# A change to a kernel

A Trainium2 kernel in raw Bass. Each change is traced through the code before it is run; then its result is given, and at the end why.

## The inputs

From the reference program:

~~~python
kernel_name = 'mk_adj_preln_d1_adj_r2_8a8af9'
_drawn_inputs = setup_inputs
def setup_inputs(seed: int=0):
    np.random.seed(seed)
    _w = jnp.asarray
    def _rec_inputs():
        import jax
        import jax.numpy as jnp
        _gk = jax.random.key(seed)
        x = -0.000929 + 1 * jax.random.normal(jax.random.fold_in(_gk, 1), (4096, 128), jnp.float32)
        _w = (1.0 + jnp.arange(4096, dtype=jnp.float32)) ** (-0.5)
        _w = _w / _w.mean()
        _pij = jnp.clip(0.00390625 * _w[:, None] * _w[None, :], 0.0, 1.0)
        _a = jax.random.uniform(jax.random.fold_in(_gk, 2), (4096, 4096)) < _pij
        _af = _a.astype(jnp.float32)
        _af = _af * jax.random.uniform(jax.random.fold_in(_gk, 3), (4096, 4096), jnp.float32, 0.05, 1)
        adj = _af
        return (x, adj)
    x, adj = _rec_inputs()
    def _L0_gnn_setup():
        import jax, jax.numpy as jnp
        import numpy as np
        N = 4096
        F_IN = 128
        F_OUT = 128
        ALPHA = 0.2
        NEG_INF = -9000000000000000.0
        def _signed_adj(key, n, p=0.002):
            r = jax.random.uniform(key, (n, n), dtype=jnp.float32)
            return jnp.where(r < p, 1.0, jnp.where(r > 1.0 - p, -1.0, 0.0)).astype(jnp.float32)
        key = jax.random.key(seed)
        k_h, k_na, k_ea, k_w, k_a = jax.random.split(key, 5)
        h = jax.random.normal(k_h, (N, F_IN), dtype=jnp.float32)
        node_adj = _signed_adj(k_na, N)
        edge_adj = _signed_adj(k_ea, N)
        lim_w = 1.414 * np.sqrt(6.0 / (F_IN + F_OUT))
        W = jax.random.uniform(k_w, (F_IN, F_OUT), dtype=jnp.float32, minval=-lim_w, maxval=lim_w)
        lim_a = 1.414 * np.sqrt(6.0 / (2 * F_OUT + 1))
        a = jax.random.uniform(k_a, (2 * F_OUT, 1), dtype=jnp.float32, minval=-lim_a, maxval=lim_a)
        return {'h': h, 'node_adj': node_adj, 'edge_adj': edge_adj, 'W': W, 'a': a}
    _L0_gnn_all = _L0_gnn_setup()
    _L0_gnn_in = {k: v for k, v in _L0_gnn_all.items() if k in ('W', 'a')}
    del _L0_gnn_all
    return {'x': x, 'adj': adj, 'L0_gnn_W': _L0_gnn_in['W'], 'L0_gnn_a': _L0_gnn_in['a']}
def setup_inputs(seed=0):
    import zlib
    import numpy as np
    out = dict(_drawn_inputs(seed))
    spreads = {}
    factors = {}
    for name, (base, spread) in spreads.items():
        noise = np.random.default_rng([zlib.crc32(name.encode()), seed]).standard_normal(out[name].shape)
        drawn = base * np.exp(spread * noise) if base else spread * noise
        out[name] = jnp.asarray(drawn.astype(out[name].dtype))
    for name, factor in factors.items():
        out[name] = (out[name] * factor).astype(out[name].dtype)
    return out
~~~

## The kernel

This version passes the check below. Parts that the changes do not touch are left out, as marked.

~~~python
import numpy as np
import concourse.bass as bass
from concourse import mybir
from contextlib import ExitStack
P = 128
FP32 = mybir.dt.float32
FP32R = mybir.dt.float32r
BF16 = mybir.dt.bfloat16
INT32 = mybir.dt.int32
ALU = mybir.AluOpType
ACT = mybir.ActivationFunctionType
AX = mybir.AxisListType
EPS = 1e-5
# ... lines 14 to 66 stand in the diff
    class S:
        x_sb = sb("x_sb", [P, T, F])
        hw = sb("hw", [P, T, F])
        uv = sb("uv", [P, T, 2])
        ident = sb("ident", [P, P])
        ones = sb("ones", [P, P])
        flag = sb("flag", [P, 1], INT32)
    return S
def main_path(nc, S, x, adj, W, a, out):
# ... lines 76 to 85 stand in the diff
    x_sb, hw, uv, ident, ones = S.x_sb, S.hw, S.uv, S.ident, S.ones
    with ExitStack() as ctx:
        def sb(name, shape, dt=FP32):
            return ctx.enter_context(nc.sbuf_tensor(name, shape, dt))
        def sem(name):
            return ctx.enter_context(nc.semaphore(name))
        W_aug = sb("W_aug", [P, F + 2])
        W_T = sb("W_T", [P, F])
        a_sb = sb("a_sb", [P, 2])
        stats = sb("stats", [P, T, 6])
        mv = sb("mv", [P, T, 2])
        var_eps = sb("var_eps", [P, T])
        std = sb("std", [P, T])
        rstd0 = sb("rstd0", [P, T])
        newton = sb("newton", [P, T])
# ... lines 101 to 131 stand in the diff
        const_ready = sem("const_ready")
        wT_done = sem("wT_done")
        wT_copied = sem("wT_copied")
# ... lines 135 to 140 left out
        hT_copied = sem("hT_copied")
        hw_done = sem("hw_done")
        hw_copied = sem("hw_copied")
# ... lines 144 to 188 stand in the diff
            nc.gpsimd.memset(ones[:, :], 1.0).then_inc(const_ready, 1)
# ... lines 190 to 216 stand in the diff
        @block.scalar
        def _(act):
            act.dma_start(W_aug[:, 0:F], W[:, :]).then_inc(w_loaded, 16)
            for c in range(2):
                act.dma_start(a_sb[:, c:c + 1], a[c * F:(c + 1) * F, :]).then_inc(w_loaded, 16)
            act.wait_ge(wT_done, 1)
            nc.scalar.activation(W_T[:, :], ps[:, 0, 0:F], ACT.Copy).then_inc(wT_copied, 1)
            act.wait_ge(wa_done, 1)
            nc.scalar.activation(W_aug[:, F:F + 2], ps[:, 1, 0:2], ACT.Copy).then_inc(wa_copied, 1)
            act.wait_ge(var_ready, 1)
            nc.scalar.activation(std[:, :], var_eps[:, :], ACT.Sqrt).then_inc(std_ready, 1)
            for g in range(NG):
                act.wait_ge(hT_done, g + 1)
# ... lines 230 to 278 stand in the diff
            nc.tensor.matmul(ps[:, 1, 0:2], W_T[:, :], a_sb[:, :], start=True, stop=True).then_inc(wa_done, 1)
            pe.wait_ge(wa_copied, 1)
            def project(g):
# ... lines 282 to 284 left out
                for k in range(GRP):
                    b = 4 + 2 * (g % 2) + k // 2
                    o = 256 * (k % 2)
                    mm = nc.tensor.matmul(ps[:, b, o:o + F + 2], hT[:, g % 2, k * P:(k + 1) * P], W_aug[:, :],
                                          start=True, stop=True)
                mm.then_inc(hw_done, 1)
            for g in range(NG):
                pe.wait_ge(xn_ready, g + 1)
# ... lines 293 to 369 stand in the diff
            def link(ins, step=None):
                if step is None:
                    steps[0] += 1
# ... lines 373 to 380 stand in the diff
                for t in range(g * XG, (g + 1) * XG):
                    last = nc.vector.bn_stats(stats[:, t, :], x_sb[:, t, :])
            link(last)
            for t in range(T):
                last = nc.vector.bn_aggr(mv[:, t, :], stats[:, t, :])
            link(last)
            nc.vector.tensor_scalar(var_eps[:, :], mv[:, :, 1], EPS, None, ALU.add).then_inc(var_ready, 1)
            v.wait_ge(std_ready, 1)
            link(nc.vector.reciprocal(rstd0[:, :], std[:, :]))
            link(nc.vector.tensor_tensor(newton[:, :], rstd0[:, :], rstd0[:, :], ALU.mult))
            link(nc.vector.tensor_tensor(newton[:, :], newton[:, :], var_eps[:, :], ALU.mult))
            link(nc.vector.tensor_scalar(newton[:, :], newton[:, :], -0.5, 1.5, ALU.mult, ALU.add))
# ... lines 393 to 399 stand in the diff
                v.wait_ge(hw_done, g + 1)
                b = 4 + 2 * (g % 2)
                src = ps[:, b:b + 2, :].rearrange("p b (h c) -> p (b h) c", h=2)
                nc.vector.tensor_copy(hw[:, g * GRP:(g + 1) * GRP, :], src[:, :, 0:F])
                nc.vector.tensor_copy(uv[:, g * GRP:(g + 1) * GRP, :], src[:, :, F:F + 2]).then_inc(hw_copied, 1)
            v.wait_ge(hw_copied, NG)
            rest = uv[:, :, 0]
            for k in range(3):
                part = cols[:, :, U_COLS.start + k]
                copied = nc.vector.tensor_copy(part, rest)
                if k < 2:
                    link(copied)
                    link(nc.vector.tensor_tensor(u_rest[:, k, :], rest, part, ALU.subtract))
# ... lines 413 to 516 stand in the diff
            link(nc.vector.tensor_reduce(verdict[:, 0:1], check[:, 0, :], AX.X, ALU.max))
            nc.vector.tensor_tensor(verdict[:, 2:3], verdict[:, 0:1], verdict[:, 1:2], ALU.max).then_inc(row_bad, 1)
            v.wait_ge(all_bad, 1)
            link(nc.vector.tensor_copy(S.flag[:, :], verdict[:, 3:4]))
def general_path(nc, S, adj, out):
    N = adj.shape[0]
    T, F = S.hw.shape[1], S.hw.shape[2]
    BIG = 2.0 ** 53
    GRP = 4
    NG = T // GRP
    hw, uv, x_sb, ident, ones = S.hw, S.uv, S.x_sb, S.ident, S.ones
    out_rows = out.rearrange("(t p) f -> p t f", p=P)
    adj_rows = adj.rearrange("(t p) n -> p t n", p=P)
    with ExitStack() as ctx:
        def sb(name, shape, dt=FP32):
            return ctx.enter_context(nc.sbuf_tensor(name, shape, dt))
        def sem(name):
            return ctx.enter_context(nc.semaphore(name))
        bcast = sb("bcast", [P, 2, N])
        row = sb("row", [P, N])
# ... lines 537 to 546 left out
        gps = ctx.enter_context(nc.psum_tensor("gps", [P, 8, 512], FP32))
# ... lines 548 to 565 left out
        def _(sp):
            with sp.If(flagged(sp)):
                with sp.Fori(0, T) as i:
                    sp.wait_ge(g_rowused, i + 1)
                    sp.dma_start(row[:, :], adj_rows[:, bass.ds(i, 1), :].rearrange("p a n -> p (a n)")).then_inc(g_row, 16)
                with sp.Fori(0, T) as i:
                    sp.wait_ge(g_rowused, i + 1 + T)
                    sp.dma_start(row[:, :], adj_rows[:, bass.ds(i, 1), :].rearrange("p a n -> p (a n)")).then_inc(g_row, 16)
                    sp.wait_ge(g_out, i + 1)
                    sp.dma_start(out_rows[:, bass.ds(i, 1), :], out_t[:, :].rearrange("p (a f) -> p a f", a=1)).then_inc(g_stored, 16)
                sp.wait_ge(g_stored, 16 * T)
        @block.scalar
        def _(act):
            with act.If(flagged(act)):
                with act.Fori(0, T) as i:
                    act.wait_ge(g_t, i + 1)
                    nc.scalar.activation(prob[:, :], t1[:, :], ACT.Exp, bias=stat[:, 1:2], scale=-BIG,
                                         accum_out=stat[:, 2:3]).then_inc(g_p, 1)
# ... lines 584 to 588 left out
        def _(pe):
            with pe.If(flagged(pe)):
                for r in range(2):
                    with pe.Fori(0, T) as i:
                        pe.wait_ge(g_diag, i + 1 + r * T)
                        for c in range(2):
                            mm = nc.tensor.matmul(gps[:, c, 0:P], ones[:, :], diag[:, c, :], start=True, stop=True)
                        mm.then_inc(g_bc, 1)
                with pe.Fori(0, T) as i:
                    pe.wait_ge(g_q, i + 1)
                    for g in range(NG):
                        if g >= 4:
                            pe.wait_ge(g_qTc, i * NG + g - 3)
                        for k in range(GRP):
                            b = g * GRP + k
                            tr = nc.tensor.transpose(gps[:, g % 4, k * P:(k + 1) * P], t2[:, b * P:(b + 1) * P], ident[:, :])
# ... lines 605 to 662 left out
def build(nc, x, adj, W, a, out):
    N, F = x.shape
    with ExitStack() as ctx:
        S = shared_tensors(nc, ctx, N // P, F)
# ... lines 667 to 669 left out
def kernel(**inputs):
# ... lines 671 to 674 left out
    for name in _INS:
        arr = np.ascontiguousarray(inputs[name])
        arrays[f"in_{name}"] = arr
        args.append(nc.dram_tensor(f"in_{name}", arr.shape, mybir.dt.from_np(arr.dtype), kind="ExternalInput").ap())
# ... lines 679 to 682 left out
~~~

## The check

Each version is built for the chip and then run in the instruction-level simulator with its race detector on. The run must end, and the outputs must be finite and agree with the reference within bounds. A version can fail by a data race, a semaphore race, a deadlock, NaN or inf, wrong values, a read of memory that it has not written, or a refusal by the build. The simulator fills memory that was never written with NaN and refuses most reads of bytes that still belong to an earlier tile. The race detector takes semaphore waits and drains, with what follows from them, as order. Queue order serves between TensorE's matmuls and transposes, except in the row-tile case below; on another engine it does not order a compute instruction's write after an earlier compute instruction's read, whatever the distance. It also counts as data races, when nothing orders them, two engines on one PSUM bank and 32-partition quadrant, reads included; two matmuls from different row tiles of one tiling mode into one bank and quadrant; and two Pool instructions in which different Q7 cores both read or both write the same 16 partitions, the cores being counted from each operand's start partition. A wait on an engine's compute instruction covers its earlier compute instructions. Most reads of SBUF or PSUM bytes last written under another tensor's name are refused, padding included.

## Change 1, to the kernel above

~~~diff
--- before.py
+++ after.py
@@ -14,53 +14,57 @@
 ALPHA = 0.2
 Z_LOW, Z_HIGH = 1e-18, 1e30
 SCORE_HIGH = 70.0
-CB = 8
+QT, CB = 4, 2
+LOADED, MASKS, TRANSPOSED, EVACUATED, RESULTS = 12, 4, 2, 4, 2
+AHEAD = 2
+OUTPUT_AFTER = 6
 F_COLS, U_COLS, ONE_COL, N_COLS = slice(0, 3), slice(3, 6), 6, 7
-class Group:
-    def __init__(self, phase, q0, pairs, low, blocks):
-        self.phase, self.q0, self.pairs, self.low = phase, q0, pairs, low
-        self.first = 0 if phase == 1 else low // CB
-        self.C = blocks // CB - self.first
-        self.gaps = {}
-        self.positions = [(h, self.first + c) for h in range(2) for c in range(self.C)]
-    def product(self, c):
-        return self.phase == 2 or c < self.low // CB
-    def transposed_slot(self, pos):
-        return pos % 3
-    def evacuated_slot(self, pos):
-        return pos % {4: 4, 3: 3, 2: 4, 1: 2}[self.C]
-    def act_masks(self):
-        if self.phase == 1:
-            return [p for p, (h, c) in enumerate(self.positions) if self.product(c)]
-        return [p for p in range(2 * self.C) if p % 2 == 0]
+MASKED, PRODUCT, OUTPUT = "masked", "product", "output"
+class Item:
+    def __init__(self, kind, visit, columns=None, pos=None):
+        self.kind, self.visit, self.columns, self.pos = kind, visit, columns, pos
+class Visit:
+    def __init__(self, number, phase, q, columns, known):
+        self.number, self.phase, self.q = number, phase, q
+        if phase == 2:
+            self.items = [Item(PRODUCT, self, c) for c in range(known, columns)]
+        else:
+            newest = QT // CB
+            masked = [Item(MASKED, self, c) for c in range(known, columns)]
+            old = [Item(PRODUCT, self, c) for c in range(max(known - newest, 0))]
+            key = lambda items, shift: [((k + shift) / len(items), it) for k, it in enumerate(items)]
+            mixed = sorted(key(masked, 0.0) + key(old, 0.5), key=lambda e: e[0])
+            self.items = [it for _, it in mixed] + [Item(PRODUCT, self, c) for c in range(max(known - newest, 0), known)]
+        for pos, it in enumerate(self.items):
+            it.pos = pos
+        self.chunks = len(self.items)
+        products = [it for it in self.items if it.kind == PRODUCT]
+        self.first_product, self.last_product = (products[0], products[-1]) if products else (None, None)
 def schedule(T):
-    blocks = T
-    bounds = [(0, 5, 0), (5, 4, 8), (9, 4, 16), (13, 3, 24)]
-    groups = [Group(phase, q0, pairs, low, blocks) for phase in (1, 2) for q0, pairs, low in bounds]
-    n = tile = masks = pair = 0
-    loads = [0] * (2 * blocks // CB)
-    for g in groups:
-        g.n0, g.tile0, g.masks0, g.pair0, g.loads0 = n, tile, masks, pair, list(loads)
-        n += g.pairs * 2 * g.C
-        tile += 2 * g.pairs
-        masks += g.pairs * len(g.act_masks())
-        pair += g.pairs
-        for s in range(2 * g.C):
-            loads[s] += g.pairs
-    for name, slot_of, far in (("load_gap", lambda g, p: p, 8), ("transposed_gap", Group.transposed_slot, 3),
-                               ("evacuated_gap", Group.evacuated_slot, 4)):
-        last = {}
-        for g in groups:
-            gaps = [far] * (2 * g.C)
-            for i in range(g.pairs):
-                for p in range(2 * g.C):
-                    n = g.n0 + i * 2 * g.C + p
-                    s = slot_of(g, p)
-                    if s in last:
-                        gaps[p] = min(gaps[p], n - last[s])
-                    last[s] = n
-            g.gaps[name] = gaps
-    return groups
+    quads, per_quad, columns = T // QT, QT // CB, T // CB
+    order = [(1, q) for q in range(quads)] + [(2, 0)] + [(2, q) for q in range(quads - 1, 0, -1)]
+    visits = [Visit(v, phase, q, columns, q * per_quad) for v, (phase, q) in enumerate(order)]
+    items, outputs, chunks = [], [], 0
+    for visit in visits:
+        for it in visit.items:
+            items.append(it)
+            chunks += 1
+            if outputs and chunks == outputs[0][0]:
+                items.append(Item(OUTPUT, outputs.pop(0)[1]))
+        visit.chunks_done = chunks
+        if visit.phase == 2:
+            outputs.append((chunks + OUTPUT_AFTER, visit))
+    items += [Item(OUTPUT, visit) for _, visit in outputs]
+    chunk = mask = product = outputs_done = 0
+    for n, it in enumerate(items):
+        it.n, it.chunk, it.mask, it.product = n, chunk, mask, product
+        if it.kind == OUTPUT:
+            it.number = outputs_done
+            outputs_done += 1
+        chunk += it.kind != OUTPUT
+        mask += it.kind == MASKED
+        product += it.kind == PRODUCT
+    return visits, items
 def shared_tensors(nc, ctx, T, F):
     def sb(name, shape, dt=FP32):
         return ctx.enter_context(nc.sbuf_tensor(name, shape, dt))
@@ -76,10 +80,12 @@
     N, F = x.shape
     T = N // P
     CW = CB * P
+    QW = QT * P
+    CHUNK = CB * QW
     GRP = 4
     NG = T // GRP
     XG = 8
-    groups = schedule(T)
+    visits, items = schedule(T)
     x_rows = x.rearrange("(t p) f -> p t f", p=P)
     out_rows = out.rearrange("(t p) f -> p t f", p=P)
     adj_rows = adj.rearrange("(t p) n -> p t n", p=P)
@@ -101,31 +107,38 @@
         rstd = sb("rstd", [P, T])
         hT = sb("hT", [P, 2, GRP * P])
         u_rest = sb("u_rest", [P, 2, T])
-        loaded_rows = sb("loaded_rows", [P, 2 * T // CB, CW])
-        high = sb("high", [P, 4, CW], FP32R)
-        low = sb("low", [P, 4, CW], FP32R)
-        mask = sb("mask", [P, 4, CW], BF16)
-        scratch = sb("scratch", [P, 2, CW], BF16)
+        ident_bf = sb("ident_bf", [P, P], BF16)
+        loaded_rows = sb("loaded_rows", [P, LOADED, CHUNK])
+        row_mask = sb("row_mask", [P, MASKS, CHUNK], BF16)
+        high = sb("high", [P, EVACUATED, CHUNK], FP32R)
+        low = sb("low", [P, EVACUATED, CHUNK], FP32R)
+        mask = sb("mask", [P, EVACUATED, CHUNK], BF16)
+        unused = sb("unused", [P, 2, CHUNK], BF16)
         G_high = sb("G_high", [P, T, F], FP32R)
         G_low = sb("G_low", [P, T, F], FP32R)
         cols = sb("cols", [P, T, N_COLS + 1], BF16)
-        G_pair = sb("G_pair", [P, 2, F])
-        f_pair = sb("f_pair", [P, 2])
-        f_rest = sb("f_rest", [P, 2, 2])
-        f_parts = sb("f_parts", [P, 2, 3], BF16)
-        acc = sb("acc", [P, T, F])
+        G_quad = sb("G_quad", [P, QT, F])
+        f_quad = sb("f_quad", [P, QT])
+        f_rest = sb("f_rest", [P, 2, QT])
+        f_parts = sb("f_parts", [P, QT, 3], BF16)
+        product_T = sb("product_T", [P, T * P])
+        xn = product_T[:, :].rearrange("p (t f) -> p t f", f=F)
+        out_rows_sb = sb("out_rows_sb", [P, 2, QT, F])
         sums = sb("sums", [P, T, N_COLS + 1])
         e_plus = sb("e_plus", [P, T])
         Z = sb("Z", [P, T])
-        joined = sb("joined", [P, 2, F])
-        small = sb("small", [P, 8])
-        least = sb("least", [P, 2 * T // CB])
-        least_loaded = sb("least_loaded", [P, 2 * T // CB])
+        Z_held = sb("Z_held", [P, T])
+        Z_inverse = sb("Z_inverse", [P, T])
+        small = sb("small", [P, QT])
+        Z_parts = sb("Z_parts", [P, QT, 3])
+        least = sb("least", [P, T // QT * T // CB])
+        first_max = sb("first_max", [P, 1])
         shift = sb("shift", [P, 1])
-        scores = sb("scores", [P, 2])
+        scores = sb("scores", [P, QT])
         check = sb("check", [P, 4, T])
         verdict = sb("verdict", [P, 4])
         ps = ctx.enter_context(nc.psum_tensor("ps", [P, 8, 512], FP32))
+        PRODUCT_BANK, SUMS_BANK = 2 * TRANSPOSED, 2 * TRANSPOSED + RESULTS
         x_loaded = [sem(f"x_loaded{g}") for g in range(T // XG)]
         w_loaded = sem("w_loaded")
         ident_zero = sem("ident_zero")
@@ -144,45 +157,53 @@
         u_ready = sem("u_ready")
         dve_step = sem("dve_step")
         pool_step = sem("pool_step")
-        chunk_loaded = [sem(f"chunk_loaded{s}") for s in range(2 * T // CB)]
+        chunk_loaded = [sem(f"chunk_loaded{s}") for s in range(LOADED)]
+        row_masked = sem("row_masked")
         transposed = sem("transposed")
         first_read = sem("first_read")
         act_masked = sem("act_masked")
         evacuated = sem("evacuated")
         multiplied = sem("multiplied")
-        tile_posted = sem("tile_posted")
+        visit_posted = sem("visit_posted")
+        first_max_ready = sem("first_max_ready")
         shift_ready = sem("shift_ready")
         scores_ready = sem("scores_ready")
         f_ready = sem("f_ready")
         G_high_ready = sem("G_high_ready")
-        G_pair_ready = sem("G_pair_ready")
+        G_quad_ready = sem("G_quad_ready")
         cols_ready = sem("cols_ready")
         G_ready = sem("G_ready")
         row_bad = sem("row_bad")
+        inverse_ready = sem("inverse_ready")
+        out_transposed = sem("out_transposed")
+        out_ready = sem("out_ready")
         all_bad = sem("all_bad")
         stored = sem("stored")
-        FREE_LOADED, FREE_EVACUATED, FREE_SUMS, FREE_PAIR = 8, 4, 2, 1
+        FREE_QUAD = 1
         block = ctx.enter_context(nc.Block())
-        def pair_loop(engine, g, body, start=0):
-            if g.pairs - start == 1:
-                body(start)
-            elif g.pairs > start:
-                with engine.Fori(start, g.pairs) as i:
-                    body(i)
         @block.sync
         def _(sp):
             for k in range(T // XG):
                 sp.dma_start(x_sb[:, k * XG:(k + 1) * XG, :],
                              x_rows[:, k * XG:(k + 1) * XG, :]).then_inc(x_loaded[k], 16)
-            for g in groups:
-                def body(i):
-                    for pos, (h, c) in enumerate(g.positions):
-                        n = g.n0 + i * 2 * g.C + pos
-                        sp.wait_ge(evacuated, n - g.gaps["load_gap"][pos] + 1 + FREE_LOADED)
-                        sp.dma_start(loaded_rows[:, pos, :].rearrange("p (a n) -> p a n", a=1),
-                                     adj_rows[:, bass.ds((g.q0 + i) * 2 + h, 1), c * CW:(c + 1) * CW])\
-                            .then_inc(chunk_loaded[pos], 16)
-                pair_loop(sp, g, body)
+            def store(it):
+                sp.wait_ge(out_ready, it.number + 1)
+                rows = slice(it.visit.q * QT, (it.visit.q + 1) * QT)
+                sp.dma_start(out_rows[:, rows, :], out_rows_sb[:, it.number % 2, :, :]).then_inc(stored, 16)
+            chunks = [it for it in items if it.kind != OUTPUT]
+            outputs = [it for it in items if it.kind == OUTPUT]
+            for it in chunks:
+                s = it.chunk % LOADED
+                while it.chunk >= LOADED and outputs and outputs[0].n < chunks[it.chunk - LOADED].n:
+                    store(outputs.pop(0))
+                if it.chunk >= LOADED:
+                    sp.wait_ge(evacuated, chunks[it.chunk - LOADED].n + 1)
+                sp.dma_start(loaded_rows[:, s, :].rearrange("p (t n) -> p t n", t=QT),
+                             adj_rows[:, it.visit.q * QT:(it.visit.q + 1) * QT,
+                                      it.columns * CW:(it.columns + 1) * CW]).then_inc(chunk_loaded[s], 16)
+            for it in outputs:
+                store(it)
+            sp.wait_ge(stored, 16 * (T // QT))
         @block.gpsimd
         def _(pool):
             nc.gpsimd.memset(ident[:, :], 0.0).then_inc(ident_zero, 1)
@@ -190,27 +211,29 @@
             pool.wait_ge(ident_zero, 1)
             nc.gpsimd.affine_select(out=ident[:, :], in_=ident[:, :], compare_op=ALU.not_equal, fill=1.0,
                                     base=0, pattern=[[-1, P]], channel_multiplier=1).then_inc(const_ready, 1)
-            pool.wait_ge(tile_posted, 1 + FREE_SUMS)
-            nc.gpsimd.partition_all_reduce(shift[:, 0:1], e_plus[:, 0:1], P, bass.bass_isa.ReduceOp.max)\
+            pool.wait_ge(const_ready, 2)
+            nc.gpsimd.tensor_copy(ident_bf[:, :], ident[:, :]).then_inc(const_ready, 1)
+            pool.wait_ge(first_max_ready, 1)
+            nc.gpsimd.partition_all_reduce(shift[:, :], first_max[:, :], P, bass.bass_isa.ReduceOp.max)\
                 .then_inc(shift_ready, 1)
-            nc.gpsimd.memset(f_rest[:, :, :], 0.0).then_inc(cols_ready, FREE_PAIR)
-            with pool.Fori(0, T // 2) as q:
+            nc.gpsimd.memset(f_rest[:, :, :], 0.0).then_inc(G_ready, FREE_QUAD)
+            with pool.Fori(0, T // QT) as q:
                 steps = 5 * q
                 pool.wait_ge(f_ready, q + 1)
-                pool.wait_ge(G_ready, q + FREE_PAIR)
-                nc.gpsimd.tensor_tensor(G_pair[:, :, :], hw[:, bass.ds(q * 2, 2), :],
-                                        f_pair[:, :].unsqueeze(2).to_broadcast([P, 2, F]), ALU.mult)\
-                    .then_inc(G_pair_ready, 1)
-                rest = f_pair[:, :]
+                pool.wait_ge(G_ready, q + FREE_QUAD)
+                nc.gpsimd.tensor_tensor(G_quad[:, :, :], hw[:, bass.ds(q * QT, QT), :],
+                                        f_quad[:, :].unsqueeze(2).to_broadcast([P, QT, F]), ALU.mult)\
+                    .then_inc(G_quad_ready, 1)
+                rest = f_quad[:, :]
                 for k in range(3):
-                    nc.gpsimd.tensor_tensor(f_parts[:, :, k], rest, ones[:, 0:2], ALU.mult).then_inc(pool_step, 1)
+                    nc.gpsimd.tensor_tensor(f_parts[:, :, k], rest, ones[:, 0:QT], ALU.mult).then_inc(pool_step, 1)
                     pool.wait_ge(pool_step, steps + 2 * k + 1)
                     if k < 2:
                         nc.gpsimd.tensor_tensor(f_rest[:, k, :], rest, f_parts[:, :, k], ALU.subtract)\
                             .then_inc(pool_step, 1)
                         pool.wait_ge(pool_step, steps + 2 * k + 2)
                         rest = f_rest[:, k, :]
-                nc.gpsimd.tensor_copy(cols[:, bass.ds(q * 2, 2), F_COLS], f_parts[:, :, :]).then_inc(cols_ready, 1)
+                nc.gpsimd.tensor_copy(cols[:, bass.ds(q * QT, QT), F_COLS], f_parts[:, :, :]).then_inc(cols_ready, 1)
             pool.wait_ge(row_bad, 1)
             nc.gpsimd.partition_all_reduce(verdict[:, 3:4], verdict[:, 2:3], P, bass.bass_isa.ReduceOp.max)\
                 .then_inc(all_bad, 1)
@@ -230,49 +253,34 @@
                 if g >= 2:
                     act.wait_ge(hw_done, g - 1)
                 nc.scalar.activation(hT[:, g % 2, :], ps[:, 2 + g % 2, :], ACT.Relu).then_inc(hT_copied, 1)
-            def pair(g, i, prev):
-                for pos, (h, c) in enumerate(g.positions):
-                    n = g.n0 + i * 2 * g.C + pos
-                    t = g.transposed_slot(pos)
-                    s = g.evacuated_slot(pos)
-                    src = ps[:, 2 * t:2 * t + 2, :].rearrange("p b n -> p (b n)")
-                    act.wait_ge(transposed, n + 1)
-                    act.wait_ge(multiplied, n - g.gaps["evacuated_gap"][pos] + 1 + FREE_EVACUATED)
-                    if not g.product(c):
-                        nc.scalar.activation(mask[:, s, :], src, ACT.Sign).then_inc(first_read, 1)
-                    else:
-                        nc.scalar.activation(high[:, s, :], src, ACT.Copy).then_inc(first_read, 1)
-                        if pos in g.act_masks():
-                            act.wait_ge(first_read, n + 1)
-                            nc.scalar.activation(mask[:, s, :], high[:, s, :].bitcast(FP32), ACT.Sign)\
-                                .then_inc(act_masked, 1)
-                    if pos == 2 and prev is not None and prev.phase == 1:
-                        q = g.pair0 + i - 1
-                        act.wait_ge(scores_ready, q + 1)
-                        act.wait_ge(cols_ready, q + FREE_PAIR)
-                        nc.scalar.activation(f_pair[:, :], scores[:, :], ACT.Exp).then_inc(f_ready, 1)
-                        act.wait_ge(f_ready, q + 1)
-                        for k in range(2):
-                            done = nc.scalar.activation(G_high[:, bass.ds(q * 2 + k, 1), :],
-                                                        hw[:, bass.ds(q * 2 + k, 1), :], ACT.Copy,
-                                                        scale=f_pair[:, k:k + 1])
-                        done.then_inc(G_high_ready, 1)
-                    if pos == min(2, 2 * g.C - 1) and prev is not None and prev.phase == 2:
-                        store(g.pair0 + i - 1)
-            def store(q):
-                act.wait_ge(tile_posted, 2 * q + 2 + FREE_SUMS)
-                t = 2 * q - T
-                act.dma_start(out_rows[:, bass.ds(t, 2), :], acc[:, bass.ds(t, 2), :]).then_inc(stored, 16)
-            prev = None
-            for g in groups:
-                pair(g, 0, prev)
-                pair_loop(act, g, lambda i: pair(g, i, g), start=1)
-                prev = g
-            store(T - 1)
-            act.wait_ge(stored, 16 * (T // 2))
+            for it in items:
+                t = it.n % TRANSPOSED
+                s = it.chunk % EVACUATED
+                if it.kind != OUTPUT:
+                    act.wait_ge(transposed, it.n + 1)
+                    if it.chunk >= EVACUATED:
+                        act.wait_ge(multiplied, it.chunk - EVACUATED + 1)
+                if it.kind == MASKED:
+                    nc.scalar.activation(mask[:, s, :], ps[:, 2 * t, :].bitcast(BF16), ACT.Copy).then_inc(first_read, 1)
+                elif it.kind == PRODUCT:
+                    nc.scalar.activation(high[:, s, :], ps[:, 2 * t:2 * t + 2, :].rearrange("p b n -> p (b n)"),
+                                         ACT.Copy).then_inc(first_read, 1)
+                    act.wait_ge(first_read, it.chunk + 1)
+                    nc.scalar.activation(mask[:, s, :], high[:, s, :].bitcast(FP32), ACT.Sign).then_inc(act_masked, 1)
+                v = it.visit.number - 1
+                if it.pos == min(3, it.visit.chunks - 1) and v >= 0 and visits[v].phase == 1:
+                    act.wait_ge(scores_ready, v + 1)
+                    if v >= 1:
+                        act.wait_ge(cols_ready, v)
+                    nc.scalar.activation(f_quad[:, :], scores[:, :], ACT.Exp).then_inc(f_ready, 1)
+                    act.wait_ge(f_ready, v + 1)
+                    for k in range(QT):
+                        done = nc.scalar.activation(G_high[:, v * QT + k, :], hw[:, v * QT + k, :], ACT.Copy,
+                                                    scale=f_quad[:, k:k + 1])
+                    done.then_inc(G_high_ready, 1)
         @block.tensor
         def _(pe):
-            pe.wait_ge(const_ready, 2)
+            pe.wait_ge(const_ready, 3)
             pe.wait_ge(w_loaded, 48)
             nc.tensor.transpose(ps[:, 0, 0:F], W_aug[:, 0:F], ident[:, :]).then_inc(wT_done, 1)
             pe.wait_ge(wT_copied, 1)
@@ -293,77 +301,80 @@
                 if g >= 2:
                     pe.wait_ge(hT_copied, g - 1)
                 for k in range(GRP):
-                    tr = nc.tensor.transpose(ps[:, 2 + g % 2, k * P:(k + 1) * P], acc[:, g * GRP + k, :], ident[:, :])
+                    tr = nc.tensor.transpose(ps[:, 2 + g % 2, k * P:(k + 1) * P], xn[:, g * GRP + k, :], ident[:, :])
                 tr.then_inc(hT_done, 1)
                 if g >= 1:
                     project(g - 1)
             project(NG - 1)
             pe.wait_ge(hw_copied, NG)
             pe.wait_ge(u_ready, 1)
-            def transpose_chunk(n, pos, slot, gap, loads):
-                pe.wait_ge(chunk_loaded[pos], 16 * loads)
-                pe.wait_ge(evacuated, n - gap + 1 + FREE_LOADED)
-                for k in range(CB):
-                    tr = nc.tensor.transpose(ps[:, 2 * slot + k // 4, (k % 4) * P:(k % 4 + 1) * P],
-                                             loaded_rows[:, pos, k * P:(k + 1) * P], ident[:, :])
+            def transpose(it):
+                t = it.n % TRANSPOSED
+                if it.kind == PRODUCT:
+                    pe.wait_ge(chunk_loaded[it.chunk % LOADED], 16 * (it.chunk // LOADED + 1))
+                elif it.kind == MASKED:
+                    pe.wait_ge(row_masked, it.mask + 1)
+                else:
+                    pe.wait_ge(visit_posted, it.visit.number + 1)
+                if it.n >= TRANSPOSED:
+                    last = items[it.n - TRANSPOSED]
+                    pe.wait_ge(evacuated, last.n + 1)
+                    if last.kind != OUTPUT:
+                        pe.wait_ge(first_read, last.chunk + 1)
+                if it.kind == OUTPUT:
+                    for k in range(QT):
+                        row = it.visit.q * QT + k
+                        tr = nc.tensor.transpose(ps[:, 2 * t, k * P:(k + 1) * P], product_T[:, row * P:(row + 1) * P],
+                                                 ident[:, :])
+                else:
+                    for j in range(CB):
+                        for k in range(QT):
+                            at = slice(k * CW + j * P, k * CW + (j + 1) * P)
+                            to = j * QW + k * P
+                            if it.kind == PRODUCT:
+                                tr = nc.tensor.transpose(ps[:, 2 * t + to // 512, to % 512:to % 512 + P],
+                                                         loaded_rows[:, it.chunk % LOADED, at], ident[:, :])
+                            else:
+                                tr = nc.tensor.transpose(ps[:, 2 * t, :].bitcast(BF16)[:, to:to + P],
+                                                         row_mask[:, it.mask % MASKS, at], ident_bf[:, :])
                 tr.then_inc(transposed, 1)
-            def multiply_chunk(g, i, pos):
-                h, c = g.positions[pos]
-                n = g.n0 + i * 2 * g.C + pos
-                s = g.evacuated_slot(pos)
-                first, last = c == g.first, pos in (g.C - 1, 2 * g.C - 1)
-                if first:
-                    pe.wait_ge(tile_posted, g.tile0 + 2 * i + h + 1)
-                if not g.product(c):
-                    pe.wait_ge(first_read, n + 1)
+            def multiply(it):
+                visit = it.visit
+                c, s, r = it.columns, it.chunk % EVACUATED, visit.number % RESULTS
+                if it.pos == 0 and visit.number >= RESULTS:
+                    pe.wait_ge(visit_posted, visit.number - RESULTS + 1)
+                if it.kind == MASKED:
+                    pe.wait_ge(first_read, it.chunk + 1)
                 else:
-                    pe.wait_ge(evacuated, n + 1 + FREE_LOADED)
-                    if pos in g.act_masks():
-                        k = g.act_masks().index(pos)
-                        pe.wait_ge(act_masked, g.masks0 + i * len(g.act_masks()) + k + 1)
-                    pe.wait_ge(G_ready, CB // 2 * (c + 1) + FREE_PAIR)
-                    pe.wait_ge(cols_ready, CB // 2 * (c + 1) + FREE_PAIR)
-                parts = []
-                if g.product(c):
-                    for k in range(CB):
-                        for left, right in ((high, G_high), (high, G_low), (low, G_high)):
-                            parts.append((ps[:, 6 + h, 0:F], left[:, s, k * P:(k + 1) * P], right[:, c * CB + k, :]))
-                if g.phase == 2:
+                    pe.wait_ge(evacuated, it.n + 1)
+                    pe.wait_ge(G_ready, c * CB // QT + 1 + FREE_QUAD)
+                    for j in range(CB):
+                        at = slice(j * QW, (j + 1) * QW)
+                        b = c * CB + j
+                        for m, (left, right) in enumerate(((G_high, high), (G_low, high), (G_high, low))):
+                            nc.tensor.matmul(ps[:, PRODUCT_BANK + r, :], left[:, b, :], right[:, s, at],
+                                             start=it is visit.first_product and j == 0 and m == 0,
+                                             stop=it is visit.last_product and j == CB - 1 and m == 2)
+                    pe.wait_ge(cols_ready, c * CB // QT + 1)
+                    pe.wait_ge(act_masked, it.product + 1)
+                if visit.phase == 2:
                     used = F_COLS
                 else:
-                    used = slice(0 if g.product(c) else U_COLS.start, N_COLS)
-                for k in range(CB):
-                    parts.append((ps[:, 6 + h, F + used.start:F + used.stop], mask[:, s, k * P:(k + 1) * P],
-                                  cols[:, c * CB + k, used]))
-                for j, (sums_out, left, right) in enumerate(parts):
-                    mm = nc.tensor.matmul(sums_out, left, right, start=first and j == 0,
-                                          stop=last and j == len(parts) - 1, skip_group_check=True)
+                    used = slice(0 if it.kind == PRODUCT else U_COLS.start, N_COLS)
+                for j in range(CB):
+                    for k in range(QT):
+                        at = slice(j * QW + k * P, j * QW + (k + 1) * P)
+                        mm = nc.tensor.matmul(ps[:, SUMS_BANK + r, k * 8 + used.start:k * 8 + used.stop], mask[:, s, at],
+                                              cols[:, c * CB + j, used], start=it.pos == 0 and j == 0 and k == 0,
+                                              stop=it.pos == visit.chunks - 1 and j == CB - 1, skip_group_check=True)
                 mm.then_inc(multiplied, 1)
-            multiplied_start = nc.tensor.matmul(ps[:, 0, 0:1], ident[:, :], ident[:, 0:1], start=True, stop=True)
-            multiplied_start.then_inc(multiplied, FREE_EVACUATED)
-            g = groups[0]
-            for pos in range(2):
-                transpose_chunk(pos, pos, pos, g.gaps["transposed_gap"][pos], 1)
-            for k, g in enumerate(groups):
-                after = groups[k + 1] if k + 1 < len(groups) else g
-                width = 2 * g.C
-                def body(i, ahead=True):
-                    for pos in range(width):
-                        p = pos + 2
-                        if p < width:
-                            transpose_chunk(g.n0 + i * width + p, p, g.transposed_slot(p), g.gaps["transposed_gap"][p],
-                                            g.loads0[p] + i + 1)
-                        elif ahead:
-                            p -= width
-                            transpose_chunk(g.n0 + (i + 1) * width + p, p, g.transposed_slot(p),
-                                            min(g.gaps["transposed_gap"][p], after.gaps["transposed_gap"][p]), g.loads0[p] + i + 2)
-                        multiply_chunk(g, i, pos)
-                if k + 1 < len(groups):
-                    pair_loop(pe, g, body)
-                else:
-                    with pe.Fori(0, g.pairs - 1) as i:
-                        body(i)
-                    body(g.pairs - 1, ahead=False)
+            for it in items[:AHEAD]:
+                transpose(it)
+            for it in items:
+                if it.n + AHEAD < len(items):
+                    transpose(items[it.n + AHEAD])
+                if it.kind != OUTPUT:
+                    multiply(it)
         @block.vector
         def _(v):
             steps = [0]
@@ -373,8 +384,6 @@
                     step = steps[0]
                 ins.then_inc(dve_step, 1)
                 v.wait_ge(dve_step, step)
-            nc.vector.memset(least[:, :], 0.0).then_inc(evacuated, FREE_LOADED)
-            nc.vector.memset(least_loaded[:, :], 0.0)
             nc.vector.memset(cols[:, :, ONE_COL], 1.0)
             for g in range(T // XG):
                 v.wait_ge(x_loaded[g], 16)
@@ -393,7 +402,7 @@
             link(nc.vector.tensor_tensor(rstd[:, :], rstd0[:, :], newton[:, :], ALU.mult))
             for g in range(NG):
                 for t in range(g * GRP, (g + 1) * GRP):
-                    last = nc.vector.tensor_scalar(acc[:, t, :], x_sb[:, t, :], mv[:, t, 0:1], rstd[:, t:t + 1],
+                    last = nc.vector.tensor_scalar(xn[:, t, :], x_sb[:, t, :], mv[:, t, 0:1], rstd[:, t:t + 1],
                                                    ALU.subtract, ALU.mult)
                 last.then_inc(xn_ready, 1)
             for g in range(NG):
@@ -413,104 +422,94 @@
                     rest = u_rest[:, k, :]
                 else:
                     copied.then_inc(u_ready, 1)
-            nc.vector.memset(small[:, 0:1], 0.0).then_inc(tile_posted, FREE_SUMS)
-            nc.vector.memset(small[:, 1:2], 0.0).then_inc(G_ready, FREE_PAIR)
-            step0 = steps[0]
-            def post(g, i, h):
-                tile = g.tile0 + 2 * i + h
-                bank = 6 + h
-                last_chunk = g.n0 + i * 2 * g.C + (h + 1) * g.C
-                v.wait_ge(multiplied, last_chunk + FREE_EVACUATED)
-                if g.phase == 1:
-                    step = step0 + tile
-                    t = bass.ds(tile, 1)
-                    used = slice(0 if g.low else U_COLS.start, N_COLS)
-                    if g.low:
-                        nc.vector.tensor_copy(acc[:, t, :], ps[:, bank:bank + 1, 0:F])
-                    nc.vector.tensor_copy(sums[:, t, used], ps[:, bank:bank + 1, F + used.start:F + used.stop])
-                    link(nc.vector.tensor_reduce(small[:, h:h + 1], ps[:, bank, F + U_COLS.start:F + U_COLS.stop],
-                                                 AX.X, ALU.add), step + 1)
-                    nc.vector.scalar_tensor_tensor(e_plus[:, t], small[:, h:h + 1], ALPHA, small[:, h:h + 1],
-                                                   ALU.mult, ALU.max).then_inc(tile_posted, 1)
+            def post(visit):
+                q, r = visit.q, visit.number % RESULTS
+                rows = slice(q * QT, (q + 1) * QT)
+                mask_sums = ps[:, SUMS_BANK + r, 0:8 * QT].rearrange("p (k c) -> p k c", c=8)
+                product = ps[:, PRODUCT_BANK + r, :]
+                all_T = product_T[:, q * QW:(q + 1) * QW]
+                v.wait_ge(multiplied, visit.chunks_done)
+                if visit.phase == 1:
+                    link(nc.vector.tensor_reduce(small[:, :], mask_sums[:, :, U_COLS], AX.X, ALU.add))
+                    link(nc.vector.scalar_tensor_tensor(e_plus[:, rows], small[:, :], ALPHA, small[:, :],
+                                                        ALU.mult, ALU.max))
+                    if visit.number == 0:
+                        nc.vector.reduce_max(first_max[:, :], e_plus[:, rows], AX.X).then_inc(first_max_ready, 1)
+                        v.wait_ge(shift_ready, 1)
+                    else:
+                        v.wait_ge(f_ready, visit.number)
+                    nc.vector.tensor_scalar(scores[:, :], e_plus[:, rows], shift[:, 0:1], SCORE_HIGH,
+                                            ALU.subtract, ALU.min).then_inc(scores_ready, 1)
+                    if q:
+                        nc.vector.tensor_copy(all_T, product)
+                    used = slice(0 if q else U_COLS.start, N_COLS)
+                    nc.vector.tensor_copy(sums[:, rows, used], mask_sums[:, :, used]).then_inc(visit_posted, 1)
                 else:
-                    row = tile - T
-                    step = step0 + T + 4 * row
-                    t = bass.ds(row, 1)
-                    f_sums = ps[:, bank:bank + 1, F + F_COLS.start:F + F_COLS.stop]
-                    parts = small[:, 4:7].unsqueeze(1)
-                    if g.low:
-                        link(nc.vector.tensor_tensor(parts, f_sums, sums[:, t, F_COLS], ALU.add), step + 1)
+                    if q:
+                        nc.vector.tensor_tensor(all_T, product, all_T, ALU.add)
+                        link(nc.vector.tensor_tensor(Z_parts[:, :, :], mask_sums[:, :, F_COLS],
+                                                     sums[:, rows, F_COLS], ALU.add))
                     else:
-                        link(nc.vector.tensor_copy(parts, f_sums), step + 1)
-                    link(nc.vector.tensor_reduce(Z[:, t], small[:, 4:7], AX.X, ALU.add), step + 2)
-                    link(nc.vector.tensor_scalar(small[:, 2:3], Z[:, t], Z_LOW, None, ALU.max), step + 3)
-                    source = ps[:, bank:bank + 1, 0:F]
-                    if g.low:
-                        nc.vector.tensor_tensor(joined[:, h:h + 1, :], source, acc[:, t, :], ALU.add)
-                        source = joined[:, h:h + 1, :]
-                    link(nc.vector.reciprocal(small[:, 3:4], small[:, 2:3]), step + 4)
-                    nc.vector.scalar_tensor_tensor(acc[:, t, :].rearrange("p a f -> p (a f)"),
-                                                   source.rearrange("p a f -> p (a f)"), small[:, 3:4],
-                                                   x_sb[:, t, :].rearrange("p a f -> p (a f)"),
-                                                   ALU.mult, ALU.add).then_inc(tile_posted, 1)
-            def relative_scores(q):
-                v.wait_ge(tile_posted, 2 * q + 2 + FREE_SUMS)
-                v.wait_ge(shift_ready, 1)
-                v.wait_ge(G_ready, q + FREE_PAIR)
-                nc.vector.tensor_scalar(scores[:, :], e_plus[:, bass.ds(q * 2, 2)], shift[:, 0:1], SCORE_HIGH,
-                                        ALU.subtract, ALU.min).then_inc(scores_ready, 1)
-            def pair(g, i, prev):
-                for pos, (h, c) in enumerate(g.positions):
-                    n = g.n0 + i * 2 * g.C + pos
-                    t = g.transposed_slot(pos)
-                    s = g.evacuated_slot(pos)
-                    src = ps[:, 2 * t:2 * t + 2, :].rearrange("p b n -> p (b n)")
-                    v.wait_ge(first_read, n + 1)
-                    if not g.product(c):
-                        v.wait_ge(evacuated, n + FREE_LOADED - 1)
-                        nc.vector.tensor_scalar(scratch[:, pos % 2, :], src, 1.0, least[:, pos:pos + 1], ALU.mult, ALU.min,
-                                                accum_out=least[:, pos:pos + 1]).then_inc(evacuated, 1)
-                    else:
-                        if g.phase == 1:
-                            v.wait_ge(evacuated, n + FREE_LOADED - 1)
-                            nc.vector.tensor_scalar(scratch[:, pos % 2, :], loaded_rows[:, pos, :], 1.0,
-                                                    least_loaded[:, pos:pos + 1], ALU.mult, ALU.min,
-                                                    accum_out=least_loaded[:, pos:pos + 1])
-                        elif pos not in g.act_masks():
-                            nc.vector.tensor_scalar(mask[:, s, :], high[:, s, :].bitcast(FP32), 0.0, None, ALU.is_gt)
-                        nc.vector.tensor_tensor(low[:, s, :], src, high[:, s, :].bitcast(FP32), ALU.subtract)\
-                            .then_inc(evacuated, 1)
-                    if pos == 0 and prev is not None:
-                        post_of(prev, g, i)
-                        if prev.phase == 1:
-                            relative_scores(g.pair0 + i - 1)
-                    if pos == 4 and prev is not None and prev.phase == 1:
-                        q = g.pair0 + i - 1
-                        v.wait_ge(G_pair_ready, q + 1)
-                        v.wait_ge(G_high_ready, q + 1)
-                        nc.vector.tensor_tensor(G_low[:, bass.ds(q * 2, 2), :], G_pair[:, :, :],
-                                                G_high[:, bass.ds(q * 2, 2), :].bitcast(FP32),
-                                                ALU.subtract).then_inc(G_ready, 1)
-                    if pos == g.C:
-                        post(g, i, 0)
-            def post_of(prev, g, i):
-                if prev is g:
-                    post(g, i - 1, 1)
-                else:
-                    post(prev, prev.pairs - 1, 1)
-            prev = None
-            for g in groups:
-                pair(g, 0, prev)
-                pair_loop(v, g, lambda i: pair(g, i, g), start=1)
-                prev = g
-            post(g, g.pairs - 1, 1)
-            steps[0] = step0 + T + 4 * T
-            everything = least_loaded[:, :]
-            nc.vector.tensor_tensor(everything, least[:, :], least_loaded[:, :], ALU.min)
+                        nc.vector.tensor_copy(all_T, product)
+                        link(nc.vector.tensor_copy(Z_parts[:, :, :], mask_sums[:, :, F_COLS]))
+                    link(nc.vector.tensor_reduce(Z[:, rows], Z_parts[:, :, :], AX.X, ALU.add))
+                    link(nc.vector.tensor_scalar(Z_held[:, rows], Z[:, rows], Z_LOW, None, ALU.max))
+                    nc.vector.reciprocal(Z_inverse[:, rows], Z_held[:, rows]).then_inc(visit_posted, 1)
+            def mask_rows(it):
+                v.wait_ge(chunk_loaded[it.chunk % LOADED], 16 * (it.chunk // LOADED + 1))
+                if it.mask >= MASKS:
+                    v.wait_ge(transposed, masked[it.mask - MASKS].n + 1)
+                nc.vector.tensor_scalar(row_mask[:, it.mask % MASKS, :], loaded_rows[:, it.chunk % LOADED, :],
+                                        0.0, None, ALU.is_gt).then_inc(row_masked, 1)
+            def finish(it):
+                s, t = it.chunk % EVACUATED, it.n % TRANSPOSED
+                if it.kind == OUTPUT:
+                    v.wait_ge(transposed, it.n + 1)
+                    v.wait_ge(visit_posted, it.visit.number + 1)
+                    if it.number >= 2:
+                        v.wait_ge(stored, 16 * (it.number - 1))
+                    for k in range(QT):
+                        row = it.visit.q * QT + k
+                        done = nc.vector.scalar_tensor_tensor(
+                            out_rows_sb[:, it.number % 2, k, :], ps[:, 2 * t, k * P:(k + 1) * P],
+                            Z_inverse[:, row:row + 1], x_sb[:, row, :], ALU.mult, ALU.add)
+                    done.then_inc(out_ready, 1)
+                    v.wait_ge(out_ready, it.number + 1)
+                    done = nc.vector.memset(small[:, 0:1], 0.0)
+                if it.visit.phase == 1:
+                    if it.kind == PRODUCT:
+                        v.wait_ge(chunk_loaded[it.chunk % LOADED], 16 * (it.chunk // LOADED + 1))
+                    if it.n >= 2:
+                        v.wait_ge(evacuated, it.n - 1)
+                    done = nc.vector.tensor_scalar(unused[:, it.n % 2, :], loaded_rows[:, it.chunk % LOADED, :], 1.0, 0.0,
+                                                   ALU.mult, ALU.min, accum_out=least[:, it.chunk:it.chunk + 1])
+                if it.kind == PRODUCT:
+                    v.wait_ge(first_read, it.chunk + 1)
+                    done = nc.vector.tensor_tensor(low[:, s, :], ps[:, 2 * t:2 * t + 2, :].rearrange("p b n -> p (b n)"),
+                                                   high[:, s, :].bitcast(FP32), ALU.subtract)
+                done.then_inc(evacuated, 1)
+            masked = [it for it in items if it.kind == MASKED]
+            for it in masked[:AHEAD]:
+                mask_rows(it)
+            for it in items:
+                if it.n + AHEAD < len(items) and items[it.n + AHEAD].kind == MASKED:
+                    mask_rows(items[it.n + AHEAD])
+                finish(it)
+                before = it.visit.number - 1
+                if it.pos == 1 and before >= 0:
+                    post(visits[before])
+                if it.pos == min(5, it.visit.chunks - 1) and before >= 0 and visits[before].phase == 1:
+                    rows = slice(before * QT, (before + 1) * QT)
+                    v.wait_ge(G_quad_ready, before + 1)
+                    v.wait_ge(G_high_ready, before + 1)
+                    nc.vector.tensor_tensor(G_low[:, rows, :], G_quad[:, :, :], G_high[:, rows, :].bitcast(FP32),
+                                            ALU.subtract).then_inc(G_ready, 1)
+                if it.n == len(items) - 2:
+                    post(visits[-1])
             link(nc.vector.tensor_scalar(check[:, 0, :], Z[:, :], Z_LOW, None, ALU.is_ge))
             nc.vector.tensor_scalar(check[:, 1, :], Z[:, :], Z_HIGH, None, ALU.is_le)
             nc.vector.tensor_scalar(check[:, 2, :], sums[:, :, ONE_COL], 0.0, None, ALU.is_gt)
-            link(nc.vector.tensor_reduce(verdict[:, 0:1], everything, AX.X, ALU.min))
+            link(nc.vector.tensor_reduce(verdict[:, 0:1], least[:, :], AX.X, ALU.min))
             nc.vector.tensor_scalar(verdict[:, 1:2], verdict[:, 0:1], 0.0, None, ALU.is_lt)
             link(nc.vector.tensor_tensor(check[:, 3, :], check[:, 0, :], check[:, 1, :], ALU.mult))
             link(nc.vector.tensor_tensor(check[:, 0, :], check[:, 2, :], check[:, 3, :], ALU.is_gt))
~~~

### Trace

1. Hunks in order.
 - Schedule: `Group` becomes `Item`/`Visit`, with QT=4, CB=2 and unrolled `items`.
 - SBUF: `loaded_rows` gets 12 slots; `row_mask`, `ident_bf`, `product_T`, `out_rows_sb` and the `Z_*` tensors are new. PSUM: banks 0-3 hold transposes, 4-5 products, 6-7 sums.
 - Semaphores: `row_masked`, `visit_posted`, `first_max_ready`, `out_ready` are new; `tile_posted` goes.
 - Sync: loads by slot, plus `store`.
 - Pool: `ident_bf`, quad loop. ACT: evacuation, exp, `G_high`.
 - PE: `transpose` two items ahead, `multiply`. DVE: `post`, `mask_rows`, `finish`, check.

2. Schedule numbers. T=32 gives 8 quads, 16 column chunks and 16 visits. In phase 1 visit q has 16-2q masked chunks and 2q products, so 16 each and 128 in all; `least` has 8*32//2 = 128 columns, which fits. Phase 2 runs q=0 (16 chunks), then q=7..1 with 2,4,6,8,10,12,14 chunks, so chunks end at 200. Every column is multiplied as a product once for each quad.

3. Space. Large tensors in KiB: `loaded_rows` 48, `row_mask` 8, `high` 16, `low` 16, `mask` 8, `unused` 4, `G_high`/`G_low` 32, `product_T` 16, `x_sb`/`hw` 32, `out_rows_sb` 4, `hT` 4. That is 188, with just under 10 of small tensors. The roughly 208 KiB the Trainium skill's SBUF page gives leaves over 10.

4. Constants. `const_ready` goes 1 (ones), 2 (ident), then Pool waits for 2 and copies `ident_bf`, giving 3; PE waits for 3. `ident_bf` is written before the first bf16 transpose.

5. Load slot reuse. Chunk 12 waits for `evacuated` of chunk 0. For a product, DVE increments it after `first_read`, which follows `transposed`, so PE's read is over. For a masked chunk both readers are DVE instructions ahead of the increment. Closed.

6. Transposed banks. Item n uses banks 2t, 2t+1 with t=n%2. PE waits for `evacuated` and `first_read` of item n-2, so both ACT's and DVE's reads of the banks are finished. ACT and DVE do not meet there either: DVE's subtraction waits for `first_read`.

7. Evacuated slots. ACT waits `multiplied, it.chunk - EVACUATED + 1` before writing `high` or `mask`; DVE's `low` write waits for `first_read` of the same chunk and inherits it. Closed.

8. Accumulation bits. In a sums bank only pos 0, j=0, k=0 has start. Later k blocks use disjoint columns k*8+used, find clear bits and overwrite. A masked first chunk touches only columns 3-6; the first product then overwrites 0-2. Product banks contain one group a visit. By the Trainium skill's PSUM rule the sums are right.

9. The exp chain, v=1. ACT waits `scores_ready` 2 and `cols_ready` 1. Could `f_quad` be overwritten while ACT's earlier `G_high` still reads it? DVE waited for `G_high_ready` 1 at visit 1, pos 5, before posting visit 1 and incrementing `scores_ready`. Pool's reads are covered by `cols_ready`. `G_ready` has increments from Pool and DVE, but DVE's first follows `G_quad_ready`, which follows Pool's own wait. Closed.

10. Does the first visit boundary run? PE calls transpose(17) before multiply(15); item 17 needs `row_masked` or a load and item 15 evacuated, both issued by DVE before its `post(visits[0])` at pos 1. Multiply(15) then raises `multiplied` to 16 and the post passes. No cycle here.

11. Output placement. Visit 8 ends at chunk count 144, so its output falls after 150. Visits 9 to 14 end at 146, 150, 156, 164, 174, 186, so outputs follow 152, 156, 162, 170, 180, 192. Visit 15 ends at 200 and would fall at 206, a count that never comes. `items += [Item(OUTPUT, visit) for _, visit in outputs]` therefore appends it directly after the last chunk. There are 208 items: the last two chunks are n=205 and 206, and the final output is n=207.

12. A middle output. Visit 9's output stands after visit 11's pos 1. PE transposes it at visit 11, pos 0, while visit 9 is posted at visit 10, pos 1. Its multiplies are issued earlier, so this wait is met.

13. The last output. At n=205, `if it.n + AHEAD < len(items)` is 207 < 208, so PE runs transpose(items[207]) before multiply(205). That transpose does `pe.wait_ge(visit_posted, it.visit.number + 1)`, a wait for 16. Who brings the sixteenth? Only `post(visits[-1])`, issued by DVE at `it.n == len(items) - 2`, i.e. 206. Its first line is `v.wait_ge(multiplied, visit.chunks_done)`, 200. The 199th and 200th `multiplied` increments belong to multiply(205) and multiply(206), both behind PE's blocked wait.

14. Could another increment reach 16? `visit_posted` is incremented once by each phase 1 and phase 2 post, 8 + 8; fifteen are possible before visit 15's. `multiplied` is incremented only by `multiply`, stopping at 198. PE waits for DVE and DVE for PE: a cycle. SP's last `out_ready` wait and Pool's `row_bad` wait then hang as well.

15. Stores. DVE waits `stored, 16 * (it.number - 1)`; for number 2 that is 16, while stores 0 and 1 may both be in flight, since SP waits only for `out_ready`. Sixteen could come from a mixture, as the Trainium skill's DMA page warns for one semaphore over two transfers. This is a possible semaphore race, depending on overlap and on how the detector counts DMA increments.

16. Other new writes. `product_T` overwrites xn after PE's transposes, ordered through `multiplied`; `Z_parts` and, in `post`, `small` are linked. These close.

17. Weighing. The cycle at items 205-207 holds on every schedule, since it follows from PE's program order. The store semaphore fault is met earlier in the program but is only possible. The forecast is a run that stops with PE and DVE waiting on each other near the end of phase 2.

Verdict before the run: it deadlocks (chance of passing: 3 in 100).

### Result

The version failed with a semaphore race.

~~~text
SemaphoreRace: DVE (I-7769) waits for semaphore $153 stored >= 16, which can be met by SP (I-369) (incremented it to 16) and also by SP (I-375) (incremented it to 32): on hardware the wait may pass after either.
~~~

## Trying a fix

Step 15 found the race: DVE's wait `stored >= 16`, at output number 2, can be met by SP's store I-369, which raises `stored` to 16, or by I-375, which raises it to 32. Steps 13 and 14 found the cycle behind it, at items 205 to 207. Both need mending.

~~~diff
--- before.py
+++ after.py
@@ -179,5 +179,5 @@
         out_ready = sem("out_ready")
         all_bad = sem("all_bad")
-        stored = sem("stored")
+        stored = [sem(f"stored{s}") for s in range(2)]
         FREE_QUAD = 1
         block = ctx.enter_context(nc.Block())
@@ -190,5 +190,6 @@
                 sp.wait_ge(out_ready, it.number + 1)
                 rows = slice(it.visit.q * QT, (it.visit.q + 1) * QT)
-                sp.dma_start(out_rows[:, rows, :], out_rows_sb[:, it.number % 2, :, :]).then_inc(stored, 16)
+                sp.dma_start(out_rows[:, rows, :], out_rows_sb[:, it.number % 2, :, :])\
+                    .then_inc(stored[it.number % 2], 16)
             chunks = [it for it in items if it.kind != OUTPUT]
             outputs = [it for it in items if it.kind == OUTPUT]
@@ -204,5 +205,6 @@
             for it in outputs:
                 store(it)
-            sp.wait_ge(stored, 16 * (T // QT))
+            for s in range(2):
+                sp.wait_ge(stored[s], 16 * (T // QT // 2))
         @block.gpsimd
         def _(pool):
@@ -372,8 +374,9 @@
                 transpose(it)
             for it in items:
-                if it.n + AHEAD < len(items):
+                if it.n + AHEAD < len(items) - 1:
                     transpose(items[it.n + AHEAD])
                 if it.kind != OUTPUT:
                     multiply(it)
+            transpose(items[-1])
         @block.vector
         def _(v):
@@ -468,5 +471,5 @@
                     v.wait_ge(visit_posted, it.visit.number + 1)
                     if it.number >= 2:
-                        v.wait_ge(stored, 16 * (it.number - 1))
+                        v.wait_ge(stored[it.number % 2], 16 * (it.number // 2))
                     for k in range(QT):
                         row = it.visit.q * QT + k
~~~

Each half of `out_rows_sb` now has its own semaphore. Output number 2 waits for 16 of its own half, and the next store there follows that wait through `out_ready`. Each semaphore ends at 64, which SP awaits. PE issues multiply(205) and multiply(206) before the last transpose, so `multiplied` reaches 200 and `visit_posted` reaches 16. One semaphore is added. The risk left is a fault in the final check, the values or left-out lines that the first stop hid. Chance of passing: 84 in 100.

The patched version passed the check.

The run confirms that the two semaphores remove the reported race and that nothing else stops the patched version, which was not run on a chip. The patch cures the fault. The move of `transpose(items[-1])` rests on the recount, as no run showed the cycle or tested that hunk alone. It gives up the two-item lead for the last output only; the stores may still overlap.

## Why change 1 failed

An increment that a wait for at least a count did not count is safe if it is ordered after the wait, or after the increments that the wait counted. Two stores in flight on one semaphore have neither order. Before the change each store read its own rows of `acc`, nothing reused them, and only the final wait, for all of the stores, read `stored`.

A chip is exposed too. The Trainium skill's DMA page says up to 16 engines post +1 separately and that two DMAs sharing a semaphore can fill each other's count. The wait could pass while store 0 still reads half 0, and DVE would overwrite it. How often is not run.

The trace in hindsight. Step 15 found the wait and the right pair of stores, but called it "a possible semaphore race, depending on overlap and on how the detector counts DMA increments". The order was not open: neither `store` nor DVE's outputs 0 and 1 wait on `stored`, so the pair is unordered on every schedule. The check's text does not define a semaphore race, but the page that step 15 cites already asks for one semaphore per in-flight slot. Step 15 also did not follow the consequence to the overwrite of `out_rows_sb`.

Step 17 then ranked the cycle of step 13 first as the certain fault, and its statement that the store fault "is only possible" is false for the same reason. Step 17 itself placed the store fault earlier in the program, and step 11's numbers bear that out: the wait of output number 2 belongs after chunk 156, while the cycle needs the last chunks, up to 200.

Step 13's cycle itself recounts correctly. No run shows it, because the race was reported first. The patched version does not have it: the bound is `len(items) - 1`, and `transpose(items[-1])` follows the loop.

To carry over. When a change lets DMAs share one completion semaphore, check for each wait on part of the total whether a DMA that it does not count is ordered after the wait, or after the increments that the wait counts. If neither holds, treat the wait as a certain fault, and rank it by where that wait falls in the program.
